# A change to a kernel

A Trainium2 kernel in Tile for eight cores. Each change is traced through the code before it is run; then its result is given, and at the end why.

## The reference

~~~python
import numpy as np
import jax
import jax.numpy as jnp
def _softmax(x, axis=-1):
    return jax.nn.softmax(x, axis=axis)
def _gelu(x):
    return jax.nn.gelu(x, approximate=True)
def _silu(x):
    return jax.nn.silu(x)
def _sigmoid(x):
    return jax.nn.sigmoid(x)
def _layernorm(x, axis=-1, eps=1e-05):
    m = jnp.mean(x, axis=axis, keepdims=True)
    v = jnp.var(x, axis=axis, keepdims=True)
    return (x - m) / jnp.sqrt(v + eps)
def _scatter_add(tgt, idx, src, axis=0):
    return tgt.at[idx].add(src)
def _segment_sum(src, seg, n):
    return jax.ops.segment_sum(src, seg, n)
kernel_name = 'mk_recurrent_d1_jaxref_r8_442af5'
def setup_float32(seed: int=0):
    np.random.seed(seed)
    _w = jnp.asarray
    def _L0_attn_setup():
        import jax, jax.numpy as jnp
        import numpy as np
        B, T, D = (1, 256, 512)
        H, G = (32, 8)
        HD = D // H
        REP = H // G
        KV_DIM = 2 * HD * G
        key = jax.random.key(0)
        k0, k1, k2, k3 = jax.random.split(key, 4)
        x = jax.random.normal(k0, (B, T, D), dtype=jnp.float32)
        Wq = jax.random.normal(k1, (D, D), dtype=jnp.float32) * 0.02
        Wkv = jax.random.normal(k2, (D, KV_DIM), dtype=jnp.float32) * 0.02
        Wo = jax.random.normal(k3, (D, D), dtype=jnp.float32) * 0.02
        bo = jnp.zeros((D,), dtype=jnp.float32)
        return {'x': x, 'Wq': Wq, 'Wkv': Wkv, 'Wo': Wo, 'bo': bo}
    _L0_attn_in = _L0_attn_setup()
    def _L0_ffn_setup():
        import jax, jax.numpy as jnp
        import numpy as np
        D_MODEL = 512
        D_HIDDEN = 1376
        RANK = 16
        BATCH, SEQ = (2, 256)
        def _matmul_lora(x, w, a, b, scale=1.0):
            out = jnp.einsum('bsd,hd->bsh', x, w)
            out = out + jnp.einsum('bsr,hr->bsh', jnp.einsum('bsd,rd->bsr', x, a), b) * scale
            return out
        key = jax.random.key(0)
        ks = jax.random.split(key, 10)
        s = 0.02
        return {'x': jax.random.normal(ks[0], (BATCH, SEQ, D_MODEL), jnp.float32), 'gate_w': jax.random.normal(ks[1], (D_HIDDEN, D_MODEL), jnp.float32) * s, 'up_w': jax.random.normal(ks[2], (D_HIDDEN, D_MODEL), jnp.float32) * s, 'down_w': jax.random.normal(ks[3], (D_MODEL, D_HIDDEN), jnp.float32) * s, 'gate_a': jax.random.normal(ks[4], (RANK, D_MODEL), jnp.float32) * s, 'gate_b': jax.random.normal(ks[5], (D_HIDDEN, RANK), jnp.float32) * s, 'up_a': jax.random.normal(ks[6], (RANK, D_MODEL), jnp.float32) * s, 'up_b': jax.random.normal(ks[7], (D_HIDDEN, RANK), jnp.float32) * s, 'down_a': jax.random.normal(ks[8], (RANK, D_HIDDEN), jnp.float32) * s, 'down_b': jax.random.normal(ks[9], (D_MODEL, RANK), jnp.float32) * s}
    _L0_ffn_in = _L0_ffn_setup()
    _d = {'L0_attn_x': _L0_attn_in['x'], 'L0_attn_Wq': _L0_attn_in['Wq'], 'L0_attn_Wkv': _L0_attn_in['Wkv'], 'L0_attn_Wo': _L0_attn_in['Wo'], 'L0_attn_bo': _L0_attn_in['bo'], 'L0_ffn_gate_w': _L0_ffn_in['gate_w'], 'L0_ffn_up_w': _L0_ffn_in['up_w'], 'L0_ffn_down_w': _L0_ffn_in['down_w'], 'L0_ffn_gate_a': _L0_ffn_in['gate_a'], 'L0_ffn_gate_b': _L0_ffn_in['gate_b'], 'L0_ffn_up_a': _L0_ffn_in['up_a'], 'L0_ffn_up_b': _L0_ffn_in['up_b'], 'L0_ffn_down_a': _L0_ffn_in['down_a'], 'L0_ffn_down_b': _L0_ffn_in['down_b']}
    _x0 = _d['L0_attn_x']
    _d['L0_attn_x'] = jax.random.normal(jax.random.fold_in(jax.random.key(0), 1), (2, 1024, 512), dtype=_x0.dtype)
    del _x0
    return _d
def reference_float32(L0_attn_x, L0_attn_Wq, L0_attn_Wkv, L0_attn_Wo, L0_attn_bo, L0_ffn_gate_w, L0_ffn_up_w, L0_ffn_down_w, L0_ffn_gate_a, L0_ffn_gate_b, L0_ffn_up_a, L0_ffn_up_b, L0_ffn_down_a, L0_ffn_down_b):
    def _L0_attn_ref(x, Wq, Wkv, Wo, bo):
        import jax, jax.numpy as jnp
        import numpy as np
        B, T, D = (1, 256, 512)
        H, G = (32, 8)
        HD = D // H
        REP = H // G
        KV_DIM = 2 * HD * G
        b, t, d = x.shape
        q = jnp.dot(x, Wq).reshape(b, t, H, HD).transpose(0, 2, 1, 3)
        kv = jnp.dot(x, Wkv).reshape(b, t, G, 2, HD).transpose(2, 3, 0, 1, 4)
        k, v = (kv[:, 0], kv[:, 1])
        k = jnp.broadcast_to(k[:, :, None], (G, b, REP, t, HD)).reshape(b, H, t, HD)
        v = jnp.broadcast_to(v[:, :, None], (G, b, REP, t, HD)).reshape(b, H, t, HD)
        scores = jnp.einsum('bhqd,bhkd->bhqk', q, k)
        causal = jnp.triu(jnp.ones((t, t), dtype=bool), 1)
        scores = jnp.where(causal[None, None], -jnp.inf, scores)
        weights = jax.nn.softmax(scores * (1.0 / HD ** 0.5), axis=-1)
        ctx = jnp.einsum('bhqk,bhkd->bhqd', weights, v)
        ctx = ctx.transpose(0, 2, 1, 3).reshape(b, t, d)
        return jnp.dot(ctx, Wo) + bo
    def _L0_ffn_ref(x, gate_w, up_w, down_w, gate_a, gate_b, up_a, up_b, down_a, down_b):
        import jax, jax.numpy as jnp
        import numpy as np
        D_MODEL = 512
        D_HIDDEN = 1376
        RANK = 16
        BATCH, SEQ = (2, 256)
        def _matmul_lora(x, w, a, b, scale=1.0):
            out = jnp.einsum('bsd,hd->bsh', x, w)
            out = out + jnp.einsum('bsr,hr->bsh', jnp.einsum('bsd,rd->bsr', x, a), b) * scale
            return out
        gate = _matmul_lora(x, gate_w, gate_a, gate_b)
        up = _matmul_lora(x, up_w, up_a, up_b)
        hidden = jax.nn.silu(gate) * up
        out = _matmul_lora(hidden, down_w, down_a, down_b)
        return out
    x = L0_attn_x
    xn = _layernorm(x, axis=-1)
    s = _L0_attn_ref(xn, L0_attn_Wq, L0_attn_Wkv, L0_attn_Wo, L0_attn_bo)
    g = _silu(_L0_ffn_ref(xn, L0_ffn_gate_w, L0_ffn_up_w, L0_ffn_down_w, L0_ffn_gate_a, L0_ffn_gate_b, L0_ffn_up_a, L0_ffn_up_b, L0_ffn_down_a, L0_ffn_down_b))
    x = x + s * g
    return x
_drawn_inputs = setup_float32
def setup_float32(seed=0):
    import zlib
    import numpy as np
    out = dict(_drawn_inputs(seed))
    spreads = {'L0_attn_bo': (0.0, 0.8)}
    factors = {'L0_attn_Wq': 8.0,
     'L0_attn_Wkv': 8.0,
     'L0_attn_Wo': 8.0,
     'L0_ffn_gate_w': 8.0,
     'L0_ffn_up_w': 8.0,
     'L0_ffn_down_w': 8.0,
     'L0_ffn_gate_a': 8.0,
     'L0_ffn_gate_b': 8.0,
     'L0_ffn_up_a': 8.0,
     'L0_ffn_up_b': 8.0,
     'L0_ffn_down_a': 8.0,
     'L0_ffn_down_b': 8.0}
    for name, (base, spread) in spreads.items():
        noise = np.random.default_rng([zlib.crc32(name.encode()), seed]).standard_normal(out[name].shape)
        drawn = base * np.exp(spread * noise) if base else spread * noise
        out[name] = jnp.asarray(drawn.astype(out[name].dtype))
    for name, factor in factors.items():
        out[name] = (out[name] * factor).astype(out[name].dtype)
    return out
def setup_inputs():
    return {k: jnp.asarray(v).astype(jnp.bfloat16) for k, v in setup_float32(0).items()}
def reference(**inputs):
    out = reference_float32(**{k: v.astype(jnp.float32) for k, v in inputs.items()})
    return jax.tree.map(lambda v: v.astype(jnp.bfloat16), out)
~~~

## The kernel

This version passes the check below. Parts that the changes do not touch are left out, as marked.

~~~python
from contextlib import ExitStack
import concourse.bass as bass
import concourse.tile as tile
from concourse import mybir
BF = mybir.dt.bfloat16
F16 = mybir.dt.float16
F32 = mybir.dt.float32
ALU = mybir.AluOpType
ACTF = mybir.ActivationFunctionType
AX = mybir.AxisListType
PSUM = bass.MemoryType.PSUM
D = 512
HID = 1376
SH = HID // 8
RANK = 16
NT = 11
# ... lines 17 to 23 stand in the diff
def hw(t):
    return 128 if t < 10 else HID - 1280
def kernel(tc: tile.TileContext, ins: dict, outs: list) -> None:
    nc = tc.nc
    ins = {k: v[:] for k, v in ins.items()}
    x = ins["L0_attn_x"]
    out = outs[0][:]
    pid = nc.partition_id()
    c = pid % 4
    b = pid // 4
    with (
        tc.tile_pool(name="const", bufs=1) as cp,
        tc.tile_pool(name="work", bufs=2) as wp,
        tc.tile_pool(name="pp", bufs=8) as pp,
        tc.tile_pool(name="ps_s", bufs=3, space=PSUM) as ps_s,
        tc.tile_pool(name="ps_a", bufs=1, space=PSUM) as ps_a,
        tc.tile_pool(name="ps_m", bufs=1, space=PSUM) as ps_m,
        tc.manual_schedule(),
    ):
        ve, ac, gp, pe = nc.vector, nc.scalar, nc.gpsimd, nc.tensor
        xown = cp.tile([128, 2, 512], BF, name="xown")
        xv = x.rearrange("b (t i f) d -> b f i t d", t=2, i=128, f=4)
        nc.sync.dma_start(out=xown[:, 0, :], in_=xv[bass.ds(b, 1), bass.ds(c, 1), :, 0, :])
        ac.dma_start(out=xown[:, 1, :], in_=xv[bass.ds(b, 1), bass.ds(c, 1), :, 1, :])
        wkv = cp.tile([128, 4, 256], BF, name="wkv")
        nc.sync.dma_start(out=wkv[:], in_=ins["L0_attn_Wkv"].rearrange("(k p) n -> p k n", p=128))
        wq = cp.tile([128, 4, 512], BF, name="wq")
        gub = cp.tile([86, 2, 2, 16], BF, name="gub")
        gua = cp.tile([112, 2, 2, 512], BF, name="gua")
        dwa = cp.tile([80, HID], BF, name="dwa")
        db = cp.tile([64, 16], BF, name="db")
        ones_f = cp.tile([128, 128], F32, name="ones_f")
# ... lines 56 to 69 stand in the diff
        nc.sync.dma_start(out=db[:], in_=ins["L0_ffn_down_b"][bass.ds(pid * 64, 64), :])
        for f in range(2):
            for r0, r1, src in (
                (0, 64, ins["L0_ffn_down_w"][bass.ds(pid * 64, 64), :]),
                (64, 80, ins["L0_ffn_down_a"]),
            ):
                nc.sync.dma_start(
# ... lines 77 to 83 stand in the diff
        rdn = cp.tile([80, 64], BF, name="rdn")
        onec = cp.tile([128, 1], BF, name="onec")
# ... lines 86 to 103 stand in the diff
                allow_small_or_imprecise_dtypes=True,
            )
        ve.memset(rgu[64:96, :, :, :], 0.0)
        wkvv = wkv[:].rearrange("p k (h g a e) -> p k h g a e", h=2, g=4, a=2)
        wk2 = cp.tile([128, 4, 4, 2, 16], BF, name="wk2")
        wv2 = cp.tile([128, 4, 2, 4, 16], BF, name="wv2")
        wq2 = cp.tile([128, 4, 4, 4, 2, 16], BF, name="wq2")
        wqv = wq[:].rearrange("p k (g h r e) -> p k h r g e", g=4, h=2, r=4)
        vaug = cp.tile([128, 2, 8, 4, 32], F16, name="vaug")
        vz = vaug[:].rearrange("p b j g e -> p (b j g) e")
        gp.memset(vz[:, :, 16:32], 0.0)
        gp.memset(vz[:, :, 16:17], 1.0)
        tab = cp.tile([128, 2, 5], F32, name="tab")
        sel = cp.tile([128, 2, 5], F32, name="sel")
        m4 = cp.tile([128, 4, 32], BF, name="m4")
        mask = cp.tile([128, 32], BF, name="mask")
        selv = cp.tile([128, 64], F16, name="selv")
        own, nown, e16, qb, qm = ([sel[:, h, i : i + 1] for h in range(2)] for i in range(5))
        half = (b, 1 - b)
        xnT = cp.tile([128, 4, 256], F16, name="xnT")
        kT = [[cp.tile([128, 4, 128], F16, name=f"kT{h}{q}") for q in range(2)] for h in range(2)]
        qT = [[cp.tile([128, 4, 128], F16, name=f"qT{h}{t}") for t in range(2)] for h in range(2)]
        stats = cp.tile([128, 2, 6], F32, name="stats")
        mv = cp.tile([128, 2, 2], F32, name="mv")
# ... lines 128 to 136 stand in the diff
                pe.matmul(pz[:], zz[:, 0:128], zz[:], start=True, stop=True)
        def place_wq():
            for h in range(2):
                for rep in range(4):
                    ve.tensor_copy(wq2[:, :, rep, :, bass.ds(half[h], 1), :].squeeze(3), wqv[:, :, h, rep])
        send = cp.tile([128, SBW], BF, name="send")
        wgu = cp.tile([128, 8, 2, 8, 86], BF, name="wgu")
        wdn = cp.tile([128, 8, NT, 64], BF, name="wdn")
        wguf = wgu[:].rearrange("p a f r s -> p a (f r s)")
        def prep_bt():
            pb = ps_s.tile([128, 4, 86], F32, name="mb", tag="S")
            for a in range(2):
                for f in range(2):
                    pe.matmul(
                        pb[96:112, 2 * a + f, :], gub[:, a, f, :], idb[0:86, 0:86], start=True, stop=True,
                        tile_position=(0, 96),
                    )
            ac.copy(rgu[96:112].rearrange("p a f s -> p (a f) s"), pb[96:112])
        def prep_bd():
            pb = ps_s.tile([128, 64], F32, name="mbd", tag="S")
            pe.matmul(pb[64:80], db[:], idb[0:64, 0:64], start=True, stop=True, tile_position=(0, 64))
            ac.copy(rdn[64:80], pb[64:80])
        def prep_gu(f):
            pw = ps_s.tile([128, 8, 128], F32, name="mw", tag="S")
            for a in range(2):
                for k in range(4):
                    pe.matmul(
                        pw[:, 4 * a + k, 0:86], gua[:, a, f, k * 128 : k * 128 + 128], rgu[:, a, f, :],
                        start=True, stop=True,
                    )
            ac.copy(
                send[:, 4 * SH * f : 4 * SH * (f + 1)].rearrange("p (a s) -> p a s", a=8), pw[:, :, 0:86]
            )
        def prep_dn():
            pd = ps_s.tile([128, 16, 64], F32, name="md", tag="S")
            for t in range(NT):
                m = hw(t)
                pe.matmul(pd[0:m, t, :], dwa[:, 128 * t : 128 * t + m], rdn[:], start=True, stop=True)
            ve.tensor_scalar(
# ... lines 176 to 216 stand in the diff
        ve.tensor_scalar(tab[:, 1, 2:3], rowi[:], 0.0, None, op0=ALU.is_equal)
# ... lines 218 to 242 stand in the diff
            if t == 0:
                pq = ps_a.tile([128, 4, 128], F32, name="mq0", tag="O")
            else:
                pq = ps_m.tile([128, 4, 128], F32, name="mq", tag="m")
            for rep in range(4):
                for k in range(4):
                    pe.matmul(
                        pq[:, rep, :], wq2[:, k, rep].rearrange("p g z e -> p (g z e)"),
                        xnT[:, k, 128 * t : 128 * t + 128], start=k == 0, stop=k == 3,
                    )
            if t == 0:
                ac.activation(qT[0][t][:], pq[:], ACTF.Identity, bias=qb[0], scale=qm[0])
                pqs.append(pq)
# ... lines 256 to 302 stand in the diff
                ve.tensor_copy(
                    vaug[:, h, 4 * q : 4 * q + 4, :, 0:16], pv[:, h].rearrange("p j (g e) -> p j g e", g=4)
                )
        def load_rest():
            gp.memset(wo[:, :, 0:1], 0.0)
            gp.memset(bo[:, 0:1], 0.0)
            for gl in range(2):
                for h in range(2):
                    nc.sync.dma_start(
                        out=wo[64 * gl : 64 * gl + 64, 2 * h : 2 * h + 2, :],
                        in_=ins["L0_attn_Wo"].rearrange("(gp gl h p) d -> gl h p gp d", gp=2, gl=2, h=2, p=64)[gl, h],
                    )
            nc.sync.dma_start(out=bo[:], in_=ins["L0_attn_bo"].unsqueeze(0))
        pending, late = [], []
        hid = cp.tile([128, NT + 1, 256], BF, name="hid")
        g2 = cp.tile([128, 2, 512], F32, name="g2")
        good = cp.tile([128, 4, 4, 4], F32, name="good")
        gsum = cp.tile([128, 2], F32, name="gsum")
        gall = cp.tile([128, 8, 2], BF, name="gall")
        goodn = cp.tile([1, 1], mybir.dt.int32, name="goodn")
        ctxT = [cp.tile([128, 4, 128], BF, name=f"ctx{t}") for t in range(2)]
        def ffn_up(tt):
            ts = slice(128 * tt, 128 * tt + 128)
            for u0 in range(0, NT, 2):
                nu = min(2, NT - u0)
                m = hw(u0)
                pg = ps_m.tile([128, 2, 2, 128], F32, name="mg", tag="m")
                for a in (1, 0):
                    for u in range(nu):
                        for k in range(4):
                            o = 128 * (u0 + u)
                            pe.matmul(
                                pg[0:m, a, u, :], wguf[:, 4 * a + k, o : o + m], xnT[:, k, ts],
                                start=k == 0, stop=k == 3,
                            )
                    if a == 1:
                        yield
                sb = wp.tile([128, 2, 2, 128], F32, name="sb")
                ve.tensor_copy(sb[0:m, :, 0:nu], pg[0:m, :, 0:nu])
                def post(u0=u0, nu=nu, m=m, sb=sb):
                    th = wp.tile([128, 2, 128], F32, name="th")
                    ac.activation(th[0:m, 0:nu], sb[0:m, 0, 0:nu], ACTF.Tanh, scale=0.5)
                    gu = wp.tile([128, 2, 128], F32, name="gu")
                    gp.tensor_tensor(gu[0:m, 0:nu], sb[0:m, 0, 0:nu], sb[0:m, 1, 0:nu], op=ALU.mult)
                    late.append(lambda: ve.scalar_tensor_tensor(
                        hid[0:m, u0 : u0 + nu, ts], th[0:m, 0:nu], 1.0, gu[0:m, 0:nu], op0=ALU.add, op1=ALU.mult
                    ))
                pending.append(post)
                yield
        def ffn_down(t):
            pf = ps_m.tile([128, 512], F32, name="mf", tag="m")
            for u in range(NT):
                m = hw(u)
                pe.matmul(
                    pf[:].rearrange("p (r d) -> p r d", r=8),
                    hid[0:m, u, t * 128 : t * 128 + 128],
                    wdn[0:m, :, u, :],
                    start=u == 0, stop=u == NT - 1,
                )
                if u % 2 and u < 10:
                    yield
            sb = wp.tile([128, 512], F32, name="sb2")
            (ac.copy if t else ve.tensor_copy)(sb[:], pf[:])
            def post():
                th = wp.tile([128, 512], F32, name="th2")
                ac.activation(th[:], sb[:], ACTF.Tanh, scale=0.5)
                late.append(lambda: ve.scalar_tensor_tensor(
                    g2[:, t, :], th[:], 1.0, sb[:], op0=ALU.add, op1=ALU.mult
                ))
            pending.append(post)
            yield
        every = [[cp.tile([128, 8, 256], BF, name=f"every{t}{q}") for q in range(2)] for t in range(2)]
        def wo_mm(t, us, first, last):
            if first:
                pos[t] = (ps_s if t else ps_m).tile([128, 512], F32, name="mo", tag="S" if t else "m")
                pe.matmul(pos[t][:], onesb[:], bo[:], start=True, stop=False)
            for u in us:
                pe.matmul(pos[t][:], ctxT[t][:, u, :], wo[:, u, :], start=False, stop=last and u == us[-1])
        pos = {}
        def finish(t, again=False):
            y = wp.tile([128, 512], F32, name="y")
            yo = wp.tile([128, 512], BF, name="yo")
            last = t == 1 and not again
            outs_ = [e[:] for e in every[t]] + ([gall[:]] if last else [])
            with tc.collective(replica_groups=GROUPS, shared_outs=outs_, sems=len(outs_)) as cc:
                incs = []
                if last:
                    ve.tensor_scalar(good[:], good[:], 0.0, None, op0=ALU.is_equal)
                    ve.tensor_reduce(gsum[:, 0:1], good[:].rearrange("p a b c -> p (a b c)"), axis=AX.X, op=ALU.add)
                    ve.tensor_copy(gsend[:, 0:1], gsum[:, 0:1])
# ... lines 393 to 401 stand in the diff
                    ))
                for q in range(2):
                    cc.wait_inc(cc.sems[q], incs[q], acquire=[every[t][q][:]])
                if last:
                    cc.wait_inc(cc.sems[2], ginc, acquire=[gall[:]])
            for q in range(2):
                qs = slice(256 * q, 256 * q + 256)
                for bb in range(2):
                    (nc.sync if bb == 0 or t == 0 else nc.scalar).dma_start(
                        out=out[bb].rearrange("(t i c) d -> t i c d", t=2, i=128, c=4)[t][:, :, qs],
                        in_=every[t][q][:, 4 * bb : 4 * bb + 4, :],
                    )
        def sets_of(t):
            d = 4 * t
            out = []
            for h in range(2):
                out += [[(h, d, 0, 0)], [(h, d + 1, 32, 0), (h, d + 3, 96, 384)]]
                if h == 0:
                    out.append([(0, d + 2, 64, 0), (1, d + 2, 64, 256)])
                out += [[(h, j, 0, 0)] for j in range(d)]
            return out
        sets = [(t, ps) for t in range(2) for ps in sets_of(t)]
        left = {(t, h): 4 + 4 * t for t in range(2) for h in range(2)}
        Os = {}
        def scores(st):
            t, ps = st
            S = [ps_s.tile([128, 2, 512], F32, name="S", tag="S") for _ in range(2)]
            for h, j, i0, c0 in ps:
                n = 128 - i0
                for g in range(4):
                    pe.matmul(
                        S[g // 2][:, g % 2, c0 : c0 + 4 * n].rearrange("p (r n) -> p r n", r=4),
# ... lines 434 to 437 left out
            return S
        def expo(st, S):
            P = pp.tile([128, 2, 512], BF, name="P")
            ac.activation(P[:], S[:], ACTF.Exp, scale=0.25)
            return P
        def masks(st, P, eng2):
            t, ps = st
            for u, (h, j, i0, c0) in enumerate(ps):
                n = 128 - i0
                if j >= 4 * t:
                    dv = P[:, :, c0 : c0 + 4 * n].rearrange("p g (r n) -> p g r n", r=4)[:, :, :, 0:32]
                    (eng2 if u else ve).tensor_tensor(
                        dv, dv, mask[:].unsqueeze(1).unsqueeze(1).to_broadcast([128, 2, 4, 32]), op=ALU.mult
                    )
        def pv(t, part, Ps):
# ... lines 453 to 465 left out
        def norm_copy(t, h):
            osb = wp.tile([128, 4, 128], BF, name="osb")
            if (t, h) == (1, 1):
                ac.copy(osb[:, 0:2], Os[t, h][:, 0:2])
# ... lines 470 to 473 left out
        def norm_div(nm):
            t, h, osb = nm
            tp = ps_a.tile([128, 6, 128], BF, name="tp", tag="O")
            pt, pc = tp[:, 0:4], tp[:, 4:6]
            for r in range(4):
                pe.transpose(pt[:, r, :], osb[:, r, :], idb[:])
            R = wp.tile([128, 4, 4], F32, name="R")
            ptv = pt.rearrange("p r (g e) -> p r g e", g=4)
            L = wp.tile([128, 4, 4], F32, name="L")
            ve.tensor_scalar(L[:], ptv[:, :, :, 16], 2.0**-104, None, op0=ALU.max)
            ve.reciprocal(R[:], L[:])
            cq = wp.tile([128, 4, 4, 16], BF, name="cq")
            ve.tensor_tensor(
                cq[:].rearrange("p g r e -> p r g e"), ptv[:, :, :, 0:16],
                R[:].unsqueeze(3).to_broadcast([128, 4, 4, 16]), op=ALU.mult,
            )
            W = wp.tile([128, 4, 4], F32, name="W")
            gp.tensor_scalar(W[:], R[:], 2.0**-120, 2.0**102, op0=ALU.max, op1=ALU.min)
            gp.tensor_tensor(good[:, 2 * t + h], W[:], R[:], op=ALU.subtract)
            return t, h, cq, pc
        def norm_ctx(nm):
            t, h, cq, pc = nm
            for u in range(2):
                pe.transpose(pc[:, u, :], cq[:, 2 * u : 2 * u + 2].rearrange("p g r e -> p (g r e)"), idb[:])
            ve.tensor_copy(ctxT[t][:, 2 * h : 2 * h + 2, :], pc)
# ... lines 499 to 512 stand in the diff
            cown = cp.tile([128, 1], F32, name="cown")
            later = cp.tile([128, 4, 4, 32], F32, name="later")
            gp.iota(pos4[:], pattern=[[1, 4]], base=0, channel_multiplier=0, allow_small_or_imprecise_dtypes=True)
            ve.tensor_copy(cown[:], pos4[:, bass.ds(c, 1)])
            gp.iota(
                later[:], pattern=[[128, 4], [1, 4], [4, 32]], base=0, channel_multiplier=-4,
                allow_small_or_imprecise_dtypes=True,
            )
            ve.tensor_scalar(later[:], later[:], cown[:], -1e30, op0=ALU.is_gt, op1=ALU.mult)
            lat = later[:].rearrange("p j f i -> p (j f i)")
            for t in range(2):
                w = 512 * (t + 1)
                for h in range(2):
                    cq = wp.tile([128, 4, 4, 16], BF, name="cq")
                    for g in range(4):
                        for r in range(4):
                            S = ps_s.tile([128, 1024], F32, name="Sx", tag="S")
                            for q in range(t + 1):
                                pe.matmul(
                                    S[:, 512 * q : 512 * q + 512], qT[h][t][32 * g : 32 * g + 32, r, :],
                                    kT[h][q][32 * g : 32 * g + 32].rearrange("p j n -> p (j n)"),
                                    start=True, stop=True,
                                )
                            ss = wp.tile([128, 1024], F32, name="ss")
                            if t:
                                ve.tensor_copy(ss[:, 0:512], S[:, 0:512])
                            ve.tensor_tensor(ss[:, w - 512 : w], S[:, w - 512 : w], lat, op=ALU.add)
                            mx = wp.tile([128, 2], F32, name="mx")
                            ve.tensor_reduce(mx[:, 0:1], ss[:, 0:w], axis=AX.X, op=ALU.max)
                            ve.tensor_scalar(mx[:, 1:2], mx[:, 0:1], -0.25, None, op0=ALU.mult)
                            px = wp.tile([128, 1024], BF, name="px")
                            ls = wp.tile([128, 2], F32, name="ls")
                            ac.activation(
                                px[:, 0:w], ss[:, 0:w], ACTF.Exp, bias=mx[:, 1:2], scale=0.25, accum_out=ls[:, 0:1]
                            )
                            ve.reciprocal(ls[:, 1:2], ls[:, 0:1])
                            tx = ps_s.tile([128, 8, 128], BF, name="tx", tag="S")
                            for j in range(w // 128):
                                pe.transpose(tx[:, j, :], px[:, 128 * j : 128 * j + 128], idb[:])
                            pxT = wp.tile([128, 8, 128], BF, name="pxT")
                            ve.tensor_copy(pxT[:, 0 : w // 128], tx[:, 0 : w // 128])
                            ox = ps_a.tile([128, 16], F32, name="ox", tag="O")
                            for j in range(w // 128):
                                pe.matmul(
                                    ox[:], pxT[:, j, :], vaug[:, h, j, g, 0:16], start=j == 0, stop=j == w // 128 - 1
                                )
                            ve.tensor_scalar(cq[:, g, r, :], ox[:], ls[:, 1:2], None, op0=ALU.mult)
                    pcx = ps_a.tile([128, 2, 128], BF, name="pcx", tag="O")
                    for u in range(2):
                        pe.transpose(pcx[:, u, :], cq[:, 2 * u : 2 * u + 2].rearrange("p g r e -> p (g r e)"), idb[:])
# ... lines 563 to 572 stand in the diff
                f()
            q.clear()
        def between(n):
            if n == 0:
                q_mm(1)
                k_recv(0, 1)
                k_recv(1, 1)
                for h in range(2):
                    gp.tensor_scalar(qT[h][1][:], qraw[:], qm[h], qb[h], op0=ALU.mult, op1=ALU.add)
# ... lines 582 to 589 stand in the diff
        def do_pv():
            nonlocal nm, stage
            while todo:
                t, part, Ps = todo.pop(0)
                if pv(t, part, Ps):
                    nm, stage = norm_copy(t, part[0]), 1
                    break
        for n, st in enumerate(sets):
            S = scores(st)
# ... lines 599 to 606 stand in the diff
                for P in old[1]:
                    masks(old[0], P, gp if n > 3 else ve)
            flush(pending)
            P1 = expo(st, S[1])
# ... lines 611 to 624 stand in the diff
                for part in ps:
                    (other if part[0] != ps[0][0] else todo).append((t, part, Ps))
                if ps[0][:2] == (1, 4 * t):
                    todo.extend(other)
                    other.clear()
                if stage != 2 and n != 1:
                    do_pv()
            flush(late)
            stage += stage > 0
            old = (st, (P0, P1))
        flush(pending)
        flush(late)
        todo.append((1, old[0][1][0], old[1]))
        do_pv()
        next(f1, None)
        next(f1, None)
        nm = norm_div(nm)
        for _ in f1:
            flush(pending)
            flush(late)
        flush(pending)
        wo_mm(1, range(2), True, False)
        norm_ctx(nm)
        flush(late)
        wo_mm(1, range(2, 4), False, True)
# ... lines 650 to 652 left out
        ve.tensor_reduce(gsum[0:1, 1:2], pgc[:], axis=AX.X, op=ALU.add)
# ... lines 654 to 657 left out
~~~

## The check

Each version is built for the chip and then run in the instruction-level simulator with its race detector on. The run must end, and the outputs must be finite and agree with the reference within bounds. A version can fail by a data race, a semaphore race, a deadlock, NaN or inf, wrong values, a read of memory that it has not written, or a refusal by the build. The simulator fills memory that was never written with NaN and refuses most reads of bytes that still belong to an earlier tile. Tile gives a tile its slot at its first write; tiles of one tag take their slots in the order in which the code first writes them, while other ready work may be reordered; a deadlock over slots is found when the kernel is built.

## Change 1, to the kernel above

~~~diff
--- before.py
+++ after.py
@@ -17,7 +17,7 @@
 SBW = 2 * 4 * SH + NT * 64
 SHIFT = 152.0
 EPS = 1e-5
-FFN_SLOT = 3
+FFN_SLOTS = (2, 3, 4) + tuple(range(6, 18))
 GROUPS = [list(range(8))]
 def input_shard_spec():
     return {}
@@ -56,14 +56,25 @@
         zz = cp.tile([128, 512], BF, name="zz")
         ve.memset(ones_f[:], 1.0)
         ve.memset(zz[:], 0.0)
-        ve.memset(gua[64:96, :, :, :], 0.0)
+        ident_f = cp.tile([128, 128], F32, name="ident_f")
+        rowi = cp.tile([128, 1], F32, name="rowi")
+        gp.affine_select(
+            out=ident_f[:], in_=ones_f[:], pattern=[[-1, 128]], compare_op=ALU.is_equal,
+            fill=0.0, base=0, channel_multiplier=1,
+        )
+        for g in range(4):
+            gp.iota(
+                rowi[32 * g : 32 * g + 32, :], pattern=[[0, 1]], base=0, channel_multiplier=1,
+                allow_small_or_imprecise_dtypes=True,
+            )
+        gp.memset(gua[64:96, :, :, :], 0.0)
         wo = cp.tile([128, 4, 512], BF, name="wo")
         bo = cp.tile([1, 512], BF, name="bo")
         def fsl(n):
             return ins[n][bass.ds(pid * SH, SH), :].rearrange("(f p) d -> p f d", p=86)
+        nc.sync.dma_start(out=wq[:], in_=ins["L0_attn_Wq"].rearrange("(k p) n -> p k n", p=128))
         for a, n in enumerate(("gate", "up")):
             nc.sync.dma_start(out=gub[:, a, :, :], in_=fsl(f"L0_ffn_{n}_b"))
-        nc.sync.dma_start(out=wq[:], in_=ins["L0_attn_Wq"].rearrange("(k p) n -> p k n", p=128))
         for a, n in enumerate(("gate", "up")):
             nc.sync.dma_start(out=gua[0:86, a, :, :], in_=fsl(f"L0_ffn_{n}_w"))
             nc.sync.dma_start(out=gua[96:112, a, :, :], in_=ins[f"L0_ffn_{n}_a"].unsqueeze(1).to_broadcast([16, 2, 512]))
@@ -77,7 +88,6 @@
                     out=dwa[r0:r1, f * 688 : f * 688 + 688].rearrange("p (r s) -> p r s", r=8),
                     in_=src.rearrange("p (r f s) -> f p r s", r=8, f=2)[f],
                 )
-        ident_f = cp.tile([128, 128], F32, name="ident_f")
         id16 = cp.tile([128, 128], F16, name="id16")
         idb = cp.tile([128, 128], BF, name="idb")
         rgu = cp.tile([112, 2, 2, 86], BF, name="rgu")
@@ -86,18 +96,8 @@
         gsend = cp.tile([128, 2], BF, name="gsend")
         onesb = cp.tile([1, 128], BF, name="onesb")
         epst = cp.tile([128, 1], F32, name="epst")
-        rowi = cp.tile([128, 1], F32, name="rowi")
         mrow = cp.tile([128, 4, 32], F32, name="mrow")
         ve.memset(epst[:], EPS)
-        gp.affine_select(
-            out=ident_f[:], in_=ones_f[:], pattern=[[-1, 128]], compare_op=ALU.is_equal,
-            fill=0.0, base=0, channel_multiplier=1,
-        )
-        for g in range(4):
-            gp.iota(
-                rowi[32 * g : 32 * g + 32, :], pattern=[[0, 1]], base=0, channel_multiplier=1,
-                allow_small_or_imprecise_dtypes=True,
-            )
         for g in range(4):
             gp.iota(
                 mrow[32 * g : 32 * g + 32, :, :], pattern=[[1, 4], [4, 32]], base=-g, channel_multiplier=-4,
@@ -128,9 +128,9 @@
         sd = cp.tile([128, 2], F32, name="sd")
         rs = cp.tile([128, 2], F32, name="rs")
         kb = cp.tile([128, 2], F32, name="kb")
-        kvs = cp.tile([128, 2, 8, 32], F16, name="kvs")
-        kraw = cp.tile([128, 8, 8, 32], F16, name="kraw")
-        vraw = cp.tile([128, 8, 8, 32], F16, name="vraw")
+        kvs = cp.tile([128, 2, 2, 4, 32], F16, name="kvs")
+        kraw = [cp.tile([128, 4, 8, 32], F16, name=f"kraw{t}") for t in range(2)]
+        vraw = [cp.tile([128, 4, 8, 32], F16, name=f"vraw{t}") for t in range(2)]
         def busy(n, pool=ps_m, tag="m"):
             pz = pool.tile([128, 512], F32, name="pz", tag=tag)
             for _ in range(n):
@@ -176,41 +176,12 @@
                 send[:, 8 * SH : SBW - 64], pd[:, 0:10].rearrange("p t d -> p (t d)"), 0.5, None, op0=ALU.mult
             )
             ve.tensor_scalar(send[0:96, SBW - 64 : SBW], pd[0:96, 10, :], 0.5, None, op0=ALU.mult)
+        warm = cp.tile([128, 1], F32, name="warm")
         ve.tensor_copy(id16[:], ident_f[:])
         ve.tensor_copy(idb[:], ident_f[:])
         ve.tensor_copy(selv[:], id16[:, bass.ds(b * 64, 64)])
-        for t in range(2):
-            ve.bn_stats(stats[:, t, :], xown[:, t, :])
-            ve.bn_aggr(mv[:, t, :], stats[:, t, :])
-            ac.activation(sd[:, t : t + 1], mv[:, t, 1:2], ACTF.Sqrt, bias=epst[:])
-        warm = cp.tile([128, 1], F32, name="warm")
-        ac.activation(warm[:], sd[:, 1:2], ACTF.Exp, scale=-1.0)
-        xns = []
-        for t in range(2):
-            ve.reciprocal(rs[:, t : t + 1], sd[:, t : t + 1])
-            xn = wp.tile([128, 512], F16, name="xn")
-            ve.tensor_scalar(
-                xn[:], xown[:, t, :], mv[:, t, 0:1], rs[:, t : t + 1], op0=ALU.subtract, op1=ALU.mult
-            )
-            xns.append(xn)
-        for h in range(2):
-            ve.tensor_copy(wk2[:, :, :, bass.ds(half[h], 1), :].squeeze(3), wkvv[:, :, h, :, 0, :])
-        pts = []
-        busy(10)
-        for t in range(2):
-            pt = ps_s.tile([128, 4, 128], F16, name="mt", tag="S")
-            for k in range(4):
-                pe.transpose(pt[:, k, :], xns[t][:, k * 128 : k * 128 + 128], id16[:])
-            pts.append(pt)
-        ve.tensor_copy(xnT[:, :, 0:128], pts[0][:])
-        ac.copy(xnT[:, :, 128:256], pts[1][:])
-        for h in range(2):
-            ve.tensor_copy(wv2[:, :, h, :, :], wkvv[:, :, h, :, 1, :])
-        ve.tensor_copy(rgu[0:86].rearrange("p a f s -> p (a f) s"), idb[0:86, 0:86].unsqueeze(1).to_broadcast([86, 4, 86]))
         ve.tensor_copy(rdn[0:64], idb[0:64, 0:64])
         ve.memset(send[96:128, SBW - 64 : SBW], 0.0)
-        prep_bt()
-        busy(1)
         ve.tensor_scalar(tab[:, 0, 0:1], rowi[:], 16.0, None, op0=ALU.is_lt)
         ve.tensor_scalar(tab[:, 1, 0:1], rowi[:], 16.0, None, op0=ALU.is_ge)
         ve.tensor_scalar(tab[:, 0, 2:3], rowi[:], 16.0, None, op0=ALU.is_equal)
@@ -218,25 +189,50 @@
         ve.tensor_scalar(tab[:, :, 1:2], tab[:, :, 0:1], -0.5, None, op0=ALU.mult)
         ve.tensor_scalar(tab[:, :, 3:4], tab[:, :, 2:3], -SHIFT, None, op0=ALU.mult)
         ve.tensor_scalar(tab[:, :, 4:5], tab[:, :, 2:3], -1.0, 1.0, op0=ALU.mult, op1=ALU.add)
+        busy(8)
+        def ln(t):
+            ve.bn_stats(stats[:, t, :], xown[:, t, :])
+            ve.bn_aggr(mv[:, t, :], stats[:, t, :])
+            ac.activation(sd[:, t : t + 1], mv[:, t, 1:2], ACTF.Sqrt, bias=epst[:])
+            if t == 0:
+                for h in range(2):
+                    ve.tensor_copy(sel[:, h : h + 1, :], tab[:, bass.ds(half[h], 1), :])
+            ve.reciprocal(rs[:, t : t + 1], sd[:, t : t + 1])
+            xn = wp.tile([128, 512], F16, name="xn")
+            ve.tensor_scalar(
+                xn[:], xown[:, t, :], mv[:, t, 0:1], rs[:, t : t + 1], op0=ALU.subtract, op1=ALU.mult
+            )
+            pt = ps_s.tile([128, 4, 128], F16, name="mt", tag="S")
+            for k in range(4):
+                pe.transpose(pt[:, k, :], xn[:, k * 128 : k * 128 + 128], id16[:])
+            return pt
+        def kv_mm(t, a):
+            w = (wk2, wv2)[a]
+            p_ = ps_s.tile([128, 128], F32, name="mk", tag="S")
+            for k in range(4):
+                pe.matmul(
+                    p_[:], w[:, k].rearrange("p a b e -> p (a b e)"), xnT[:, k, 128 * t : 128 * t + 128],
+                    start=k == 0, stop=k == 3,
+                )
+            (ac.copy if t else ve.tensor_copy)(kvs[:, a, t].rearrange("p j s -> p (j s)"), p_[:])
+        pt0 = ln(0)
+        pt1 = ln(1)
+        ac.activation(warm[:], sd[:, 1:2], ACTF.Exp, scale=-1.0)
         for h in range(2):
-            ve.tensor_copy(sel[:, h : h + 1, :], tab[:, bass.ds(half[h], 1), :])
+            ve.tensor_copy(wk2[:, :, :, bass.ds(half[h], 1), :].squeeze(3), wkvv[:, :, h, :, 0, :])
+        ve.tensor_copy(xnT[:, :, 0:128], pt0[:])
+        for h in range(2):
+            ve.tensor_copy(wv2[:, :, h, :, :], wkvv[:, :, h, :, 1, :])
+        kv_mm(0, 0)
+        kv_mm(0, 1)
+        ve.tensor_copy(rgu[0:86].rearrange("p a f s -> p (a f) s"), idb[0:86, 0:86].unsqueeze(1).to_broadcast([86, 4, 86]))
         place_wq()
+        ve.tensor_copy(xnT[:, :, 128:256], pt1[:])
         ve.tensor_scalar(m4[:], mrow[:], 0.0, None, op0=ALU.is_ge)
         ve.tensor_copy(mask[:].unsqueeze(1), m4[:, bass.ds(c, 1), :])
         ve.memset(onesb[:], 1.0)
         ve.memset(onec[:], 1.0)
         ve.memset(gsend[:], 0.0)
-        kf = kvs[:].rearrange("p a j s -> p a (j s)")
-        pk = []
-        for a, w in enumerate((wk2, wv2)):
-            p_ = ps_s.tile([128, 256], F32, name="mk", tag="S")
-            for k in range(4):
-                pe.matmul(
-                    p_[:], w[:, k].rearrange("p a b e -> p (a b e)"), xnT[:, k, :], start=k == 0, stop=k == 3,
-                )
-            pk.append(p_)
-        ac.copy(kf[:, 0, :], pk[0][:])
-        ac.copy(kf[:, 1, :], pk[1][:])
         qraw = cp.tile([128, 4, 128], F16, name="qraw")
         pqs = []
         def q_mm(t):
@@ -256,47 +252,49 @@
             else:
                 ve.tensor_copy(qraw[:], pq[:])
         stack = ExitStack()
-        cc = stack.enter_context(
-            tc.collective(replica_groups=GROUPS, shared_outs=[kraw[:], vraw[:], wgu[:], wdn[:]], sems=5)
-        )
-        incs = [
-            cc.remote_dma_broadcast_einops(
-                dst[:], kvs[:, a], remote_sem=cc.sems[a], repeat="R p j s -> S p j R s"
-            )
-            for a, dst in enumerate((kraw, vraw))
-        ]
+        landing = [kraw[0][:], vraw[0][:], wgu[:], kraw[1][:], vraw[1][:], wdn[:]]
+        cc = stack.enter_context(tc.collective(replica_groups=GROUPS, shared_outs=landing, sems=7))
+        def cast(n, dst, src, pattern):
+            inc = cc.remote_dma_broadcast_einops(dst, src, remote_sem=cc.sems[n], repeat=pattern)
+            return lambda: cc.wait_inc(cc.sems[n], inc, acquire=[dst])
+        def cast_kv(t):
+            return [cast(2 * t + a, (kraw, vraw)[a][t][:], kvs[:, a, t], "R p j s -> S p j R s") for a in range(2)]
+        def cast_gu(f):
+            return cast(
+                4 + f, wgu[:, :, f], send[:, 4 * SH * f : 4 * SH * (f + 1)].rearrange("p (a s) -> p a s", a=8),
+                "R p a s -> S p a R s",
+            )
+        def cast_dn():
+            return cast(
+                6, wdn[:], send[:, 8 * SH :].rearrange("p (t d) -> p t d", d=64), "R p t d -> S p R t d"
+            )
+        lands = cast_kv(0)
+        q_mm(0)
+        prep_bt()
         prep_gu(0)
+        lands.append(cast_gu(0))
+        kv_mm(1, 0)
+        kv_mm(1, 1)
         prep_bd()
-        q_mm(0)
         prep_gu(1)
-        for f in range(2):
-            incs.append(cc.remote_dma_broadcast_einops(
-                wgu[:, :, f], send[:, 4 * SH * f : 4 * SH * (f + 1)].rearrange("p (a s) -> p a s", a=8),
-                remote_sem=cc.sems[2 + f], repeat="R p a s -> S p a R s",
-            ))
-        for a, dst in enumerate((kraw[:], vraw[:], wgu[:, :, 0], wgu[:, :, 1])):
-            cc.wait_inc(cc.sems[a], incs[a], acquire=[dst])
-        def send_down():
-            inc = cc.remote_dma_broadcast_einops(
-                wdn[:], send[:, 8 * SH :].rearrange("p (t d) -> p t d", d=64),
-                remote_sem=cc.sems[4], repeat="R p t d -> S p R t d",
-            )
-            cc.wait_inc(cc.sems[4], inc, acquire=[wdn[:]])
-            stack.close()
+        lands += cast_kv(1)
+        lands.append(cast_gu(1))
         def k_recv(h, q):
             eng = gp if q or h else ve
-            if q == 0 and h == 0:
-                ve.tensor_scalar(kb[:, 0:1], kraw[:, 0, 0, 0:1], nown[0], e16[0], op0=ALU.mult, op1=ALU.add)
+            if q == 0:
+                ve.tensor_scalar(
+                    kb[:, h : h + 1], kraw[0][:, 0, 4 * h, 0:1], nown[h], e16[h], op0=ALU.mult, op1=ALU.add
+                )
             eng.tensor_scalar(
                 kT[h][q][:].rearrange("p j (c s) -> p j c s", c=4),
-                kraw[:, 4 * q : 4 * q + 4, 4 * h : 4 * h + 4, :], own[h], kb[:, h : h + 1], op0=ALU.mult, op1=ALU.add,
+                kraw[q][:, :, 4 * h : 4 * h + 4, :], own[h], kb[:, h : h + 1], op0=ALU.mult, op1=ALU.add,
             )
         def v_recv(q):
             pv = ps_m.tile([128, 2, 4, 64], F32, name="mvv", tag="m")
             for h in range(2):
                 for jj in range(4):
                     pe.matmul(
-                        pv[:, h, jj, :], vraw[:, 4 * q + jj, 4 * h : 4 * h + 4, :].rearrange("p c s -> p (c s)"),
+                        pv[:, h, jj, :], vraw[q][:, jj, 4 * h : 4 * h + 4, :].rearrange("p c s -> p (c s)"),
                         selv[:], start=True, stop=True,
                     )
             for h in range(2):
@@ -393,9 +391,12 @@
                     ginc = cc.remote_dma_broadcast_einops(
                         gall[:], gsend[:], remote_sem=cc.sems[2], repeat="R p f -> S p R f"
                     )
+                if not last:
+                    ve.scalar_tensor_tensor(y[:], pos[t][:], 0.5, g2[:, t], op0=ALU.mult, op1=ALU.mult)
                 for q in range(2):
                     qs = slice(256 * q, 256 * q + 256)
-                    ve.scalar_tensor_tensor(y[:, qs], pos[t][:, qs], 0.5, g2[:, t, qs], op0=ALU.mult, op1=ALU.mult)
+                    if last:
+                        ve.scalar_tensor_tensor(y[:, qs], pos[t][:, qs], 0.5, g2[:, t, qs], op0=ALU.mult, op1=ALU.mult)
                     ve.tensor_tensor(yo[:, qs], y[:, qs], xown[:, t, qs], op=ALU.add)
                     incs.append(cc.remote_dma_broadcast_einops(
                         every[t][q][:], yo[:, qs], remote_sem=cc.sems[q], repeat="R p f -> S p R f"
@@ -499,14 +500,15 @@
         def fill1():
             yield from ffn_up(0)
             yield from ffn_down(0)
+            up1 = ffn_up(1)
+            yield next(up1)
+            yield next(up1)
             wo_mm(0, range(1), True, False)
             yield
             wo_mm(0, range(1, 4), False, True)
-            flush(pending)
-            flush(late)
             finish(0)
             yield
-            yield from ffn_up(1)
+            yield from up1
             yield from ffn_down(1)
         def exact():
             pos4 = cp.tile([128, 4], F32, name="pos4")
@@ -563,10 +565,13 @@
                     ve.tensor_copy(ctxT[t][:, 2 * h : 2 * h + 2, :], pcx[:])
                 wo_mm(t, range(4), True, True)
                 finish(t, again=True)
+        prep_dn()
+        lands.append(cast_dn())
+        for land in lands:
+            land()
+        stack.close()
         k_recv(0, 0)
-        ve.tensor_scalar(kb[:, 1:2], kraw[:, 0, 4, 0:1], nown[1], e16[1], op0=ALU.mult, op1=ALU.add)
-        prep_dn()
-        send_down()
+        k_recv(1, 0)
         f1 = fill1()
         def flush(q):
             for f in q:
@@ -582,8 +587,9 @@
             elif n == 1:
                 v_recv(0)
                 busy(1, ps_a, "O")
-            elif n == 2:
-                busy(3)
+            elif n == 3:
+                load_rest()
+            elif n == 5:
                 v_recv(1)
         todo, old, nm, stage = [], None, None, 0
         other = []
@@ -599,8 +605,6 @@
             P0 = expo(st, S[0])
             if n == 0:
                 ve.tensor_scalar(qT[1][0][:], pqs[0][:], qm[1], qb[1], op0=ALU.mult, op1=ALU.add)
-                k_recv(1, 0)
-                load_rest()
             if stage == 3:
                 norm_ctx(nm)
             if old is not None:
@@ -611,14 +615,14 @@
             if n == 2:
                 do_pv()
             between(n)
-            if n >= FFN_SLOT:
+            if n in FFN_SLOTS:
                 next(f1, None)
             if stage == 3:
                 stage = 0
                 do_pv()
             elif stage == 2:
                 nm = norm_div(nm)
-            if n >= FFN_SLOT:
+            if n in FFN_SLOTS:
                 next(f1, None)
             if old is not None:
                 (t, ps), Ps = old
~~~

### Trace

1. Hunks in order.
 - `FFN_SLOT = 3` becomes `FFN_SLOTS = (2, 3, 4) + tuple(range(6, 18))`.
 - `ident_f`, `rowi`, the `affine_select` and the `rowi` iotas move up; the `gua[64:96]` memset goes to `gp`; the `wq` load precedes `gub`.
 - `kvs` becomes `[128,2,2,4,32]`; `kraw` and `vraw` become two `[128,4,8,32]` tiles each.
 - Layernorm, transposes and K/V projections become `ln(t)` and `kv_mm(t,a)`; PSUM tag "S" order changes.
 - The collective gets six landing views and 7 semaphores; all waits move after `prep_dn`.
 - `k_recv` and `v_recv` index `kraw[q]`, `vraw[q]`; `kb` moves into `k_recv`.
 - `finish` computes `y` whole when not last.
 - `fill1` runs two steps of `up1` before `wo_mm(0)` and loses two flushes.
 - `v_recv(1)` moves to n=5, `load_rest` to n=3, `k_recv(1,0)` before the loop.

2. Early constants. `affine_select` reads `ones_f`, and `ve.memset(ones_f[:], 1.0)` stands above it. `rowi` has all four 32-row blocks written before the first `tab` line. `gp.memset(gua[64:96, ...])` overlaps the weight DMA into `gua[0:86]` on rows 64 to 85; the memset comes first in the code, and Tile orders the later write behind it. The operand is SBUF, so GpSimd may write it.

3. Are `sel` and its source written before use inside `ln(0)`? `tab` columns 0 and 2 are written for both halves (the surviving `tab[:, 1, 2:3]` line included), then columns 1, 3 and 4, all on `ve` above `busy(8)`. `sel[:, h : h + 1, :]` copies them in `ln(0)`. The first reader is `q_mm(0)` with `bias=qb[0], scale=qm[0]`, later. `sd[:, 1:2]` is read by the `warm` Exp after `ln(1)` wrote it.

4. Tag "S" has 3 slots. First writes run mt0, mt1, mk, mk, mb, mw, mk, mk, mbd, mw, md. mt0, mt1 and the first mk take the slots. The second mk needs mt0 back: `ve.tensor_copy(xnT[:, :, 0:128], pt0[:])` stands before `kv_mm(0, 0)`. mb needs a slot: either the first mk (copied by `ve`) or mt1 (`xnT[:, :, 128:256]` copy) has been released, and both copies precede `prep_bt()`.
 Could `ve` stall on something PE does later? Between these copies it runs `rgu`, which needs `idb`, and `place_wq`, which needs the `wq` DMA. Neither needs mb. No cycle there. Later tiles each have an ACT or `ve` copy directly after their matmuls. A mw or md tile is 8·128·4 or 16·64·4 = 4096 bytes, the same two banks as Sx.

5. `kv_mm` shapes. `p_` is `[128,128]`: 128 token columns, one accumulation group per bank with `start=k == 0`. The copy fills `kvs[:, a, t]` as 4·32 = 128. t=0 reads only `xnT[:, k, 0:128]`; t=1 reads 128:256 and is called after the pt1 copy. Old j = 4t + j', so `kraw[q][:, jj]` equals old `kraw[:, 4q+jj]`. The broadcast `"R p j s -> S p j R s"` from `[4,32]` to `[4,8,32]` agrees with `kraw[t]`.

6. Semaphores. `cast(2 * t + a, ...)` gives 0,1 then 2,3; `4 + f` gives 4,5; `cast_dn` gives 6. Seven distinct indices for `sems=7`, one increment source each, so no wait can be met by another cast. Each lambda closes over the parameters of its own `cast` call, so `n`, `inc` and `dst` do not slip. Acquired: both halves of `kraw` and `vraw`, `wgu[:, :, 0]`, `wgu[:, :, 1]`, `wdn`: every landing view.
 Can cores wait on each other before sending? All seven casts are issued before the `for land in lands` loop, and nothing producing their sources reads a landed tile. That closes the cross-core cycle.

7. Sources of the casts. `send[:, 0:688]` is written by `prep_gu(0)` (8·86 = 688 columns) before `cast_gu(0)`; `prep_gu(1)` precedes `cast_gu(1)`. For `cast_dn`, `prep_dn` writes columns from 8·SH to SBW−64 on all rows and rows 0:96 of the last 64, while `ve.memset(send[96:128, SBW - 64 : SBW], 0.0)` fills the rest. `rgu` gets rows 64:96 zeroed, then 0:86, then 96:112 in `prep_bt`, all before `prep_gu(0)`. `rdn[64:80]` comes from `prep_bd()` before `prep_dn()`.

8. Receives. `k_recv(0,0)` and `k_recv(1,0)` write `kb` columns 0 and 1 on `ve` from `kraw[0][:, 0, 4 * h, 0:1]`. The n=0 calls with q=1 read them later. Input `kraw[q][:, :, 4h:4h+4, :]` is `[128,4,4,32]`, matching the `kT` view.

9. FFN counts. `ffn_up` yields 12, `ffn_down` 6. Total: 12 + 6 + 2 + 1 + 1 + 10 + 6 = 38, as before. Slots: 15 · 2 = 30, two more after the loop reach #32, which ends `up1`; the remaining 6 are `ffn_down(1)`. The tail keeps its alignment.

10. Tag "m" has one slot. Does `v_recv(1)` at n=5 meet an open `pg`? n=2,3,4 consume #1 to #6, three full groups, and #6 ends after `ve.tensor_copy(sb...)`, so the slot is free. At n=2 the previous holder is `v_recv(0)` from n=1, fully copied out.
 Is `vaug[:, :, 4:8]` ready? Sets 0 to 4 are t=0; set 5 is (1, j=4), whose P enters `todo` at n=6. `v_recv(1)` is at n=5, earlier.

11. The removed flushes: is `g2[:, 0]` written before `finish(0)`? #18 (end of `ffn_down(0)`) is the second next of the ninth slot, n=11. At n=12 `flush(pending)` emits its tanh and n=12's `flush(late)` writes `g2[:, 0, :]`. #19 and #20 at n=12 are the `up1` steps; #21 and #22 at n=13 run `wo_mm(0)` and `finish(0)`. So the write is one iteration ahead.
 The `hid` tail: group u0=10 ends at #12 (n=8), its late write is emitted at n=9, and `ffn_down(0)` reads u=10 at #18, n=11.

12. `mo` in the "m" slot: #20 has copied out `pg` before `wo_mm(0, range(1), True, False)`; no "m" tile is first written between #21 and #22, and the `y` operation releases `mo` before `up1` resumes. `wo` and `bo` are loaded at n=3, read at n=13. `ctxT[0]` is read one iteration later than before. Part of `pv` and `norm_copy` is left out, but the printed stage logic handles t=0 well before n=13.

13. `finish`: the whole `y` takes one PSUM input `pos[t]` and SBUF `g2[:, t]`, both `[128,512]`, legal on VectorE; the last call keeps halves. `exact()` uses the not-last branch, with the same shapes.

14. Weighing: no fault followed to a failure. The riskiest new access is `g2[:, 0]` in `finish(0)` without the flushes, closed by `flush(late)` at the end of n=12; next is `v_recv(1)` on the single "m" slot, closed by #6, which has copied out `pg` at n=4. The forecast is that the version should pass.

Verdict before the run: it passes the check (chance of passing: 88 in 100).

### Result

The version passed the check.

## Why change 1 passed

A near version gave wrong values:

~~~text
AssertionError: relative error 4.597119e-01 > 2e-2
assert 0.4597118583059812 < 0.02
~~~

From that version to this one (the hunks that bear on the fault; 6 others are left out):

~~~diff
--- before.py
+++ after.py
@@ -57,4 +57,16 @@
         ve.memset(ones_f[:], 1.0)
         ve.memset(zz[:], 0.0)
+        ident_f = cp.tile([128, 128], F32, name="ident_f")
+        rowi = cp.tile([128, 1], F32, name="rowi")
+        gp.affine_select(
+            out=ident_f[:], in_=ones_f[:], pattern=[[-1, 128]], compare_op=ALU.is_equal,
+            fill=0.0, base=0, channel_multiplier=1,
+        )
+        for g in range(4):
+            gp.iota(
+                rowi[32 * g : 32 * g + 32, :], pattern=[[0, 1]], base=0, channel_multiplier=1,
+                allow_small_or_imprecise_dtypes=True,
+            )
+        gp.memset(gua[64:96, :, :, :], 0.0)
         wo = cp.tile([128, 4, 512], BF, name="wo")
         bo = cp.tile([1, 512], BF, name="bo")
@@ -85,16 +96,7 @@
         gsend = cp.tile([128, 2], BF, name="gsend")
         onesb = cp.tile([1, 128], BF, name="onesb")
-        rowi = cp.tile([128, 1], F32, name="rowi")
+        epst = cp.tile([128, 1], F32, name="epst")
         mrow = cp.tile([128, 4, 32], F32, name="mrow")
-        gp.affine_select(
-            out=ident_f[:], in_=ones_f[:], pattern=[[-1, 128]], compare_op=ALU.is_equal,
-            fill=0.0, base=0, channel_multiplier=1,
-        )
-        for g in range(4):
-            gp.iota(
-                rowi[32 * g : 32 * g + 32, :], pattern=[[0, 1]], base=0, channel_multiplier=1,
-                allow_small_or_imprecise_dtypes=True,
-            )
-        gp.memset(gua[64:96, :, :, :], 0.0)
+        ve.memset(epst[:], EPS)
         for g in range(4):
             gp.iota(
~~~

The easiest break is the padding clear of `gua`. `gp.memset(gua[64:96, :, :, :], 0.0)` covers 32 partitions, and the DMA into `gua[0:86, a, :, :]` covers 64 to 85 of them, so whichever is written later in the code owns those 22 rows. The rule comes from the code and Tile: overlapping writes are kept in code order. In the passing version the memset stands above the gate and up loads. The weights land last, and rows 86 to 95 stay zero for the contraction over 112 partitions in `prep_gu`.

The near version has the same memset behind the `mrow` tile, after those loads. Tile orders it without any race, so the clear erases 22 of the 86 weight rows in each half of gate and up. `prep_gu` then sends only the low-rank term for them: finite, but wrong. The message, `relative error 4.597119e-01 > 2e-2`, names no buffer, but these lines alone force a wrong result.

The printed hunks also show that the near version has no `epst` tile where these hunks add it, and six further hunks are left out. No run separates the share of those differences (not run).

The kernel before the change cleared these rows above the loads with `ve.memset(gua[64:96, :, :, :], 0.0)`.

On a chip. No chip run of this version is shown, and a pass in the simulator leaves that open.

The trace in hindsight. The forecast was right. Step 2 decided it: it found the overlap on rows 64 to 85 and closed it with "the memset comes first in the code". The pass agrees with step 11's count that `g2[:, 0]` is written at n=12 and used at n=13, and step 10's free "m" slot at n=5. Step 12 leaned partly on left-out lines of `pv` and `norm_copy`. Step 14 ranked `g2` and `v_recv(1)` as the riskiest and left out the `gua` order, which is where the near version failed.

To carry over. When a padding memset is moved or given to another engine, compare its rows with every DMA into the same tile. If they overlap, check that the memset still stands before the load, because Tile keeps the code order and no race is reported.
